# A change to a kernel

A Trainium2 kernel in raw Bass. Each change is traced through the code before it is run; then its result is given, and at the end why.

## The inputs

From the reference program:

~~~python
kernel_name = 'mk_macaron_d1_jaxref_r8_3f3598'
~~~

The reference program's inputs, by name, type and shape:

~~~text
L0_attn_x: float32 [2, 1024, 128]
L0_attn_q_w1: float32 [128, 128]
L0_attn_q_b1: float32 [128]
L0_attn_q_w2: float32 [128, 128]
L0_attn_q_b2: float32 [128]
L0_attn_k_w1: float32 [128, 128]
L0_attn_k_b1: float32 [128]
L0_attn_k_w2: float32 [128, 128]
L0_attn_k_b2: float32 [128]
L0_attn_v_w: float32 [128, 128]
L0_attn_v_b: float32 [128]
L0_attn_g_w: float32 [128, 128]
L0_attn_g_b: float32 [128]
L0_attn_p_w: float32 [128, 128]
L0_attn_p_b: float32 [128]
L0_ffn_cn_w1: float32 [128, 128]
L0_ffn_cn_b1: float32 [128]
L0_ffn_cn_w2: float32 [128, 64]
L0_ffn_cn_b2: float32 [64]
L0_ffn_cn_w3: float32 [64, 32]
L0_ffn_cn_b3: float32 [32]
L0_ffn_cn_w4: float32 [32, 1]
L0_ffn_cn_b4: float32 [1]
L0_ffn_gc_w1: float32 [128, 64]
L0_ffn_gc_b1: float32 [64]
L0_ffn_gc_w2: float32 [64, 32]
L0_ffn_gc_b2: float32 [32]
L0_ffn_gc_w3: float32 [32, 1]
L0_ffn_gc_b3: float32 [1]
L0_ffn_adaptive_range: float32 [1]
~~~

## The kernel

This version passes the check below.

~~~python
import concourse.bass as bass
import concourse.mybir as mybir
from concourse.alu_op_type import AluOpType as ALU
from contextlib import ExitStack
B, N, D, H = 2, 1024, 128, 16
HD = D // H
SLOTS = B * N // D
T = N // SLOTS
GROUPS, GS = 4, SLOTS // 4
GW = GS * D
CYCLES = 3
ITEMS = CYCLES * GROUPS
SCALE = HD ** -0.5
EPS = 1e-5
EXP_TOP = 2.0 ** 60
BASE_COUPLING = 0.1
EARLY = dict(ident=(0, 128), w1=(128, 256), w1t=(256, 384), vec=(384, 400), sel=(400, 402))
NET = dict(w2=(0, 64), w3=(64, 128), w4=(128, 132), gc1=(132, 196), gc2=(196, 228), gc3=(228, 229))
ATT = dict(q1=(0, 128), k1=(128, 256), v=(256, 384), g=(384, 512), q2=(512, 640), k2=(640, 768),
           p=(768, 896), mask=(896, 1024), ones=(1024, 1152))
VEC = dict(b1=0, b2=1, b3=2, q1=3, k1=4, v=5, b4=6, gc1=7, gc2=8, gc3=9, range=10)
ROWS = dict(g=0, q2=1, k2=2, p=3)
def width(table):
    return max(end for _, end in table.values())
def build(nc, x, early, net, att, rows, out):
    f32, bf16 = mybir.dt.float32, mybir.dt.bfloat16
    ACT = mybir.ActivationFunctionType
    scratch = nc.dram_tensor("x_mid_scratch", (B * N, D), f32).ap()
    with ExitStack() as ctx:
        def sb(name, shape, dt=f32):
            return ctx.enter_context(nc.sbuf_tensor(name, shape, dt))
        def sem(name):
            return ctx.enter_context(nc.semaphore(name))
        early_sb = sb("early_sb", [128, width(EARLY)])
        net_sb = sb("net_sb", [128, width(NET)])
        att_sb = sb("att_sb", [128, width(ATT)])
        rows_sb = sb("rows_sb", [3, 4 * D])
        def E(name):
            return early_sb[:, EARLY[name][0]:EARLY[name][1]]
        def W(name, parts=128):
            return net_sb[0:parts, NET[name][0]:NET[name][1]]
        def A(name):
            return att_sb[:, ATT[name][0]:ATT[name][1]]
        def vec(name, parts=128):
            at = EARLY["vec"][0] + VEC[name]
            return early_sb[0:parts, at:at + 1]
        ident = E("ident")
        derived = sb("derived", [128, 4])
        half_b4, half_gb3, range_07, range_03 = (derived[:, i:i + 1] for i in range(4))
        minus_half = sb("minus_half", [128, GS])
        ones_bf = sb("ones_bf", [128, 128], bf16)
        row_rest = sb("row_rest", [3, 4 * D])
        row_hi = sb("row_hi", [3, 4 * D], bf16)
        row_mid = sb("row_mid", [3, 4 * D], bf16)
        row_lo = sb("row_lo", [3, 4 * D], bf16)
        row_pick = sb("row_pick", [3, 4 * D])
        row_part = sb("row_part", [3, 4 * D])
        bias_rows = sb("bias_rows", [128, 4 * D], bf16)
        x_in = sb("x_in", [128, SLOTS, D])
        x_mid = sb("x_mid", [128, SLOTS, D])
        x_att = sb("x_att", [128, SLOTS, D])
        x_out = sb("x_out", [128, SLOTS, D])
        ln = sb("ln", [128, SLOTS, D])
        tln = sb("tln", [128, SLOTS, D])
        lnT = sb("lnT", [128, SLOTS * D])
        pq = sb("pq", [128, SLOTS, 2, D])
        pre = sb("pre", [128, SLOTS, D])
        rot = sb("rot", [128, SLOTS, D])
        token_sum = sb("token_sum", [128, 2, GROUPS, B])
        stats = sb("stats", [128, 3 * GROUPS, GS, 6])
        moments = sb("moments", [128, 3 * GROUPS, GS, 2])
        small = sb("small", [128, 3 * GROUPS, 4, GS])
        h1 = sb("h1", [128, 2, GW])
        h2 = sb("h2", [128, 2, GW // 2])
        h3 = sb("h3", [128, 2, GW // 4])
        tf = sb("tf", [128, 2 * ITEMS, GS])
        coef = sb("coef", [128, 2 * GROUPS, 16, GS])
        gf = sb("gf", [128, 2, 8])
        g2x = sb("g2x", [32, 2, 128])
        alpha = sb("alpha", [128, 2])
        h1q = sb("h1q", [128, B, SLOTS, T])
        h1k = sb("h1k", [128, B, SLOTS, T])
        vT = sb("vT", [128, B, SLOTS, T])
        gate = sb("gate", [128, SLOTS, D])
        qk = sb("qk", [128, 8, GS, D])
        am = sb("am", [128, B, D])
        ai = sb("ai", [128, B, D])
        zr = sb("zr", [128, B, D])
        zi = sb("zi", [128, B, D])
        mix = sb("mix", [128, B, D])
        og = sb("og", [128, H, SLOTS, HD])
        ogT = sb("ogT", [128, H, D])
        bank = [ctx.enter_context(nc.psum_tensor(f"bank{i}", [128, 512], f32)) for i in range(8)]
        trans_ps = bank[0:2]
        pq_ps = bank[2:4]
        l2_ps, l3_ps, l4_ps, gf_ps = bank[4:8]
        x_loaded = [sem(f"x_loaded{g}") for g in range(GROUPS)]
        early_loaded, net_loaded, att_loaded, rows_loaded = (
            sem(n) for n in ("early_loaded", "net_loaded", "att_loaded", "rows_loaded"))
        x_mid_stored, x_att_loaded, out_stored = (sem(n) for n in ("x_mid_stored", "x_att_loaded", "out_stored"))
        consts_ready, signs_ready, bias_rows_ready, pool_step, dve_step = (
            sem(n) for n in ("consts_ready", "signs_ready", "bias_rows_ready", "pool_step", "dve_step"))
        stats_ready, moments_ready, rstd_ready, ln_ready, tln_ready = (
            sem(n) for n in ("stats_ready", "moments_ready", "rstd_ready", "ln_ready", "tln_ready"))
        trans_done, trans_read, pq_done, pq_read = (
            sem(n) for n in ("trans_done", "trans_read", "pq_done", "pq_read"))
        coupling_ready, rot_ready, finish_coef_ready, twisted_ready = (
            sem(n) for n in ("coupling_ready", "rot_ready", "finish_coef_ready", "twisted_ready"))
        pre_ready, l2_done, gelu2_done, l3_done, gelu3_done, l4_done, tanh_done = (
            sem(n) for n in ("pre_ready", "l2_done", "gelu2_done", "l3_done", "gelu3_done", "l4_done", "tanh_done"))
        gf_pe, gf_act, x_mid_ready, x_out_ready = (sem(n) for n in ("gf_pe", "gf_act", "x_mid_ready", "x_out_ready"))
        proj1_done, proj1_read, qk_done, exp_done, clamp_done, log_done, soft_done = (
            sem(n) for n in ("proj1_done", "proj1_read", "qk_done", "exp_done", "clamp_done", "log_done",
                             "soft_done"))
        a_done, am_ready, zsum_done, mix_ready, mixed_done, og_ready, proj_done, x_att_ready = (
            sem(n) for n in ("a_done", "am_ready", "zsum_done", "mix_ready", "mixed_done", "og_ready",
                             "proj_done", "x_att_ready"))
        def use_ln(f, g):
            return 24 * f + (0, 1, 3, 5)[g]
        def use_pre(f, s):
            return 24 * f + ((2, 4, 6, 7)[s] if s < GROUPS else GROUPS + s)
        def use_ln_att(g):
            return 16 + g
        def use_og(hg):
            return 20 + hg
        LN_SRC = [x_in, x_mid, x_att]
        def group(t, g):
            return t[:, GS * g:GS * g + GS]
        block = ctx.enter_context(nc.Block())
        @block.sync
        def _(sp):
            x_v = x.rearrange("(p s) f -> p s f", p=128)
            for g in range(GROUPS):
                sp.dma_start(group(x_in, g), x_v[:, GS * g:GS * g + GS, :]).then_inc(x_loaded[g], 16)
            sp.dma_start(rows_sb[:, :], rows).then_inc(rows_loaded, 16)
            sp.dma_start(att_sb[:, :], att).then_inc(att_loaded, 16)
            s_v = scratch.rearrange("(p s) f -> p s f", p=128)
            for g in range(GROUPS):
                sp.wait_ge(x_mid_ready, g + 1)
                sp.dma_start(s_v[:, GS * g:GS * g + GS, :], group(x_mid, g)).then_inc(x_mid_stored, 16)
            sp.wait_ge(x_mid_stored, 16 * GROUPS)
            for b in range(B):
                sp.dma_start(x_att[T * b:T * b + T, :, :],
                             scratch[N * b:N * b + N, :].rearrange("(h t) f -> t h f", t=T)
                             ).then_inc(x_att_loaded, 16)
            for g in range(GROUPS):
                sp.wait_ge(x_out_ready, g + 1)
                for b in range(B):
                    dst = out[N * b + GS * T * g:N * b + GS * T * (g + 1), :].rearrange("(h t) f -> t h f", t=T)
                    sp.dma_start(dst, x_out[T * b:T * b + T, GS * g:GS * g + GS, :]).then_inc(out_stored, 16)
            sp.wait_ge(out_stored, 16 * GROUPS * B)
        @block.gpsimd
        def _(pool):
            steps = [0]
            def then(ins):
                steps[0] += 1
                ins.then_inc(pool_step, 1)
                pool.wait_ge(pool_step, steps[0])
            def rstd(n, apply):
                mv, o = moments[:, n], small[:, n]
                pool.wait_ge(moments_ready, n + 1)
                nc.gpsimd.tensor_scalar(o[:, 0], mv[:, :, 0], -1.0, 0.0, ALU.mult, ALU.add)
                then(nc.gpsimd.tensor_scalar(o[:, 1], mv[:, :, 1], 1.0, EPS, ALU.mult, ALU.add))
                then(nc.gpsimd.tensor_tensor(o[:, 2], o[:, 1], minus_half[:, :], ALU.pow))
                ins = nc.gpsimd.tensor_tensor(o[:, 3], o[:, 2], o[:, 0], ALU.mult)
                ins.then_inc(rstd_ready, 1)
                if apply:
                    pool.wait_ge(rstd_ready, n + 1)
                    layer, g = divmod(n, GROUPS)
                    for j in range(GS):
                        last = nc.gpsimd.tensor_scalar(ln[:, GS * g + j], LN_SRC[layer][:, GS * g + j],
                                                       o[:, 2, j:j + 1], o[:, 3, j:j + 1], ALU.mult, ALU.add)
                    last.then_inc(ln_ready, 1)
            def rotate(f, g):
                pool.wait_ge(coupling_ready, ITEMS * f + g + 1)
                for j in range(GS):
                    at = GS * g + j
                    last = nc.gpsimd.tensor_scalar(rot[:, at], pq[:, at, 0], coef[:, GROUPS * f + g, 0, j:j + 1],
                                                   -1.0, ALU.mult, ALU.mult)
                then(last)
                nc.gpsimd.tensor_tensor(group(rot, g), group(rot, g), group(pq, g)[:, :, 1],
                                        ALU.add).then_inc(rot_ready, 1)
            def scale_twisted(f, g):
                pool.wait_ge(tln_ready, GROUPS * f + g + 1)
                pool.wait_ge(finish_coef_ready, GROUPS * f + g + 1)
                for j in range(GS):
                    t = tln[:, GS * g + j]
                    last = nc.gpsimd.tensor_scalar(t, t, coef[:, GROUPS * f + g, 12, j:j + 1], 0.0,
                                                   ALU.mult, ALU.add)
                last.then_inc(twisted_ready, 1)
            nc.gpsimd.memset(minus_half[:, :], -0.5)
            nc.gpsimd.memset(ones_bf[:, :], 1.0)
            then(nc.gpsimd.memset(bias_rows[:, :], 0.0))
            rstd(0, apply=False)
            pool.wait_ge(early_loaded, 16)
            pool.wait_ge(rstd_ready, 1)
            for p in (0, 96):
                m = early_sb[p:p + 32, EARLY["w1t"][0]:EARLY["w1t"][1]]
                ins = nc.gpsimd.tensor_scalar(m, m, -1.0, 0.0, ALU.mult, ALU.add)
                ins.then_inc(signs_ready, 1)
            pool.wait_ge(signs_ready, 2)
            nc.gpsimd.tensor_scalar(half_b4, vec("b4"), 0.5, 0.0, ALU.mult, ALU.add)
            nc.gpsimd.tensor_scalar(half_gb3, vec("gc3"), 0.5, 0.0, ALU.mult, ALU.add)
            nc.gpsimd.tensor_scalar(range_07, vec("range"), 0.7, 0.0, ALU.mult, ALU.add)
            nc.gpsimd.tensor_scalar(range_03, vec("range"), 0.3, 0.0, ALU.mult, ALU.add).then_inc(consts_ready, 1)
            for g in range(1, GROUPS):
                rstd(g, apply=False)
            pool.wait_ge(rows_loaded, 16)
            then(nc.gpsimd.tensor_copy(row_hi[:, :], rows_sb[:, :]))
            then(nc.gpsimd.tensor_tensor(row_rest[:, :], rows_sb[:, :], row_hi[:, :], ALU.subtract))
            then(nc.gpsimd.tensor_copy(row_mid[:, :], row_rest[:, :]))
            then(nc.gpsimd.tensor_tensor(row_rest[:, :], row_rest[:, :], row_mid[:, :], ALU.subtract))
            then(nc.gpsimd.tensor_scalar(row_pick[:, :], row_hi[:, :], ident[0:3, 0:1], 0.0, ALU.mult, ALU.add))
            then(nc.gpsimd.tensor_scalar(row_part[:, :], row_mid[:, :], ident[0:3, 1:2], 0.0, ALU.mult, ALU.add))
            then(nc.gpsimd.tensor_tensor(row_pick[:, :], row_pick[:, :], row_part[:, :], ALU.add))
            then(nc.gpsimd.tensor_scalar(row_part[:, :], row_rest[:, :], ident[0:3, 2:3], 0.0, ALU.mult, ALU.add))
            nc.gpsimd.tensor_tensor(bias_rows[0:3, :], row_pick[:, :], row_part[:, :],
                                    ALU.add).then_inc(bias_rows_ready, 1)
            pool.wait_ge(bias_rows_ready, 1)
            for g in range(GROUPS):
                rotate(0, g)
            for g in range(GROUPS):
                scale_twisted(0, g)
                if g >= 1:
                    rstd(GROUPS + g - 1, apply=True)
            rstd(2 * GROUPS - 1, apply=True)
            for g in range(GROUPS):
                rstd(2 * GROUPS + g, apply=True)
            for g in range(GROUPS):
                rotate(1, g)
            for g in range(GROUPS):
                scale_twisted(1, g)
        @block.scalar
        def _(act):
            act.dma_start(early_sb[:, :], early).then_inc(early_loaded, 16)
            act.dma_start(net_sb[:, :], net).then_inc(net_loaded, 16)
            nc.scalar.preload_act_table_set("gelu_and_others")
            def take_transposed(use, dst, func=ACT.Identity, bias=0.0):
                act.wait_ge(trans_done, use + 1)
                nc.scalar.activation(dst, trans_ps[use % 2][:, :], func, bias=bias).then_inc(trans_read, 1)
            def gelu1(f, s):
                n = ITEMS * f + s
                if n >= 2:
                    act.wait_ge(l2_done, n - 1)
                take_transposed(use_pre(f, s), h1[:, n % 2], ACT.Gelu, vec("b1"))
            def gelu2(f, s):
                n = ITEMS * f + s
                act.wait_ge(l2_done, n + 1)
                if n >= 2:
                    act.wait_ge(l3_done, n - 1)
                nc.scalar.activation(h2[:, n % 2], l2_ps[:, 0:GW // 2], ACT.Gelu,
                                     bias=vec("b2")).then_inc(gelu2_done, 1)
            def gelu3(f, s):
                n = ITEMS * f + s
                act.wait_ge(l3_done, n + 1)
                if n >= 2:
                    act.wait_ge(l4_done, n - 1)
                nc.scalar.activation(h3[:, n % 2], l3_ps[:, 0:GW // 4], ACT.Gelu,
                                     bias=vec("b3")).then_inc(gelu3_done, 1)
            def tanh(f, s):
                n = ITEMS * f + s
                act.wait_ge(l4_done, n + 1)
                nc.scalar.activation(tf[:, n], l4_ps[:, 0:GS], ACT.Tanh, bias=half_b4, scale=0.5
                                     ).then_inc(tanh_done, 1)
            def take_ln(f, g):
                act.wait_ge(trans_done, use_ln(f, g) + 1)
                for b in range(B):
                    src = trans_ps[use_ln(f, g) % 2][:, :].rearrange("p (s b t) -> p b s t", s=GS, b=B)[:, b]
                    dst = lnT[:, GW * g:GW * g + GW].rearrange("p (s b t) -> p b s t", s=GS, b=B)[:, b]
                    last = nc.scalar.activation(dst, src, ACT.Identity, accum_out=token_sum[:, f, g, b:b + 1])
                last.then_inc(trans_read, 1)
            def take_pq(f, g):
                for half in range(2):
                    act.wait_ge(pq_done, 2 * (GROUPS * f + g) + half + 1)
                    at = GS * g + 2 * half
                    nc.scalar.activation(pq[:, at:at + 2].rearrange("p s k e -> p (s k e)"), pq_ps[half][:, :],
                                         ACT.Identity).then_inc(pq_read, 1)
            def twist(f, g):
                src = group(ln, g).rearrange("p s (q e) -> p s q e", q=4)
                dst = group(tln, g).rearrange("p s (q e) -> p s q e", q=4)
                nc.scalar.activation(dst[:, :, 0:4:3], src[:, :, 2:0:-1], ACT.Identity)
                nc.scalar.activation(dst[:, :, 1:3], src[:, :, 3::-3], ACT.Identity,
                                     scale=-1.0).then_inc(tln_ready, 1)
            def context_step(f, k):
                act.wait_ge(gf_pe, 3 * f + k + 1)
                if k == 0:
                    ins = nc.scalar.activation(gf[0:64, f, 2:4], gf_ps[0:64, 8:10], ACT.Gelu, bias=vec("gc1", 64),
                                               scale=1.0 / N)
                elif k == 1:
                    wide = gf_ps[0:32, 16:18].unsqueeze(2).to_broadcast([32, B, T])
                    ins = nc.scalar.activation(g2x[:, f, :].rearrange("p (b t) -> p b t", b=B), wide, ACT.Gelu,
                                               bias=vec("gc2", 32))
                else:
                    ins = nc.scalar.activation(gf[:, f, 6:7], gf_ps[:, 24:25], ACT.Tanh, bias=half_gb3, scale=0.5)
                ins.then_inc(gf_act, 1)
            def ffn(f):
                take_ln(f, 0)
                take_ln(f, 1)
                take_pq(f, 0)
                for k in range(ITEMS + 2):
                    if 1 <= k < ITEMS + 1:
                        gelu2(f, k - 1)
                    if k < ITEMS:
                        gelu1(f, k)
                    if k in (2, 3):
                        context_step(f, 2 * (k - 2))
                    if k >= 2:
                        tanh(f, k - 2)
                    if 1 <= k < ITEMS + 1:
                        gelu3(f, k - 1)
                    if k + 2 < GROUPS:
                        take_ln(f, k + 2)
                    if k + 1 < GROUPS:
                        take_pq(f, k + 1)
                    if k == 2:
                        context_step(f, 1)
                    if GROUPS <= k < 2 * GROUPS:
                        twist(f, k - GROUPS)
            act.wait_ge(early_loaded, 16)
            act.wait_ge(consts_ready, 1)
            ffn(0)
            for g in range(GROUPS):
                take_transposed(use_ln_att(g), lnT[:, GW * g:GW * g + GW])
                for i, (dst, bias) in enumerate(((h1q, vec("q1")), (h1k, vec("k1")), (vT, vec("v")), (gate, 0.0))):
                    act.wait_ge(proj1_done, 4 * g + i + 1)
                    if i == 3:
                        d, src = group(dst, g).rearrange("p s e -> p (s e)"), bank[2 + i][:, :]
                    else:
                        d = dst[:, :, GS * g:GS * g + GS, :].rearrange("p b s t -> p s b t")
                        src = bank[2 + i][:, :].rearrange("p (s b t) -> p s b t", s=GS, b=B)
                    nc.scalar.activation(d, src, ACT.Gelu, bias=bias).then_inc(proj1_read, 1)
            nc.scalar.preload_act_table_set("natural_log_exp_and_others")
            for n in range(8 + 2):
                if n < 8:
                    act.wait_ge(qk_done, n + 1)
                    e = qk[:, n].rearrange("p s e -> p (s e)")
                    nc.scalar.activation(e, bank[2 + n % 4][:, :], ACT.Exp).then_inc(exp_done, 1)
                if n >= 2:
                    act.wait_ge(clamp_done, n - 1)
                    e = qk[:, n - 2].rearrange("p s e -> p (s e)")
                    nc.scalar.activation(e, e, ACT.Ln, bias=1.0).then_inc(log_done, 1)
            nc.scalar.preload_act_table_set("gelu_and_others")
            for hg in range(GROUPS):
                take_transposed(use_og(hg), group(ogT, hg).rearrange("p h e -> p (h e)"))
            ffn(1)
        @block.vector
        def _(dve):
            steps = [0]
            def then(ins):
                steps[0] += 1
                ins.then_inc(dve_step, 1)
                dve.wait_ge(dve_step, steps[0])
            def bn_stats(n):
                layer, g = divmod(n, GROUPS)
                if layer == 0:
                    dve.wait_ge(x_loaded[g], 16)
                else:
                    dve.wait_ge((x_mid_ready, x_att_ready)[layer - 1], g + 1)
                for j in range(GS):
                    last = nc.vector.bn_stats(stats[:, n, j], LN_SRC[layer][:, GS * g + j])
                last.then_inc(stats_ready, 1)
                dve.wait_ge(stats_ready, n + 1)
                for j in range(GS):
                    last = nc.vector.bn_aggr(moments[:, n, j], stats[:, n, j])
                last.then_inc(moments_ready, 1)
            def normalise(g):
                dve.wait_ge(rstd_ready, g + 1)
                for j in range(GS):
                    last = nc.vector.tensor_scalar(ln[:, GS * g + j], x_in[:, GS * g + j],
                                                   small[:, g, 2, j:j + 1], small[:, g, 3, j:j + 1],
                                                   ALU.mult, ALU.add)
                last.then_inc(ln_ready, 1)
            def cf(f, g, a, b=None):
                c = coef[:, GROUPS * f + g]
                return c[:, a] if b is None else c[:, a:b]
            def coupling(f, s):
                n = ITEMS * f + s
                dve.wait_ge(tanh_done, n + 1)
                nc.vector.tensor_scalar(cf(f, s % GROUPS, s // GROUPS), tf[:, n], range_03, alpha[:, f:f + 1],
                                        ALU.mult, ALU.add).then_inc(coupling_ready, 1)
                dve.wait_ge(coupling_ready, n + 1)
            def update(f, s):
                cycle, g = divmod(s, GROUPS)
                coupling(f, s - GROUPS)
                if cycle == 2:
                    dve.wait_ge(rot_ready, GROUPS * f + g + 1)
                for j in range(GS):
                    at = GS * g + j
                    if cycle == 1:
                        turn, base = pq[:, at, 1], pq[:, at, 0]
                    else:
                        turn, base = rot[:, at], pre[:, at]
                    last = nc.vector.scalar_tensor_tensor(
                        pre[:, at], turn, cf(f, g, cycle - 1)[:, j:j + 1], base, ALU.mult, ALU.add)
                last.then_inc(pre_ready, 1)
                if cycle == 2:
                    nc.vector.tensor_tensor(cf(f, g, 3), cf(f, g, 0), cf(f, g, 1), ALU.mult)
                    then(nc.vector.tensor_tensor(cf(f, g, 4), cf(f, g, 0), cf(f, g, 1), ALU.add))
                    for row, src, by, plus in ((5, 3, -0.5, 0.5), (8, 3, -0.5, 0.5), (6, 4, 0.5, 0.0),
                                               (7, 4, -0.5, 0.0)):
                        nc.vector.tensor_scalar(cf(f, g, row), cf(f, g, src), by, plus, ALU.mult, ALU.add)
            def finish(f, g):
                src, dst = ((x_in, x_mid), (x_att, x_out))[f]
                coupling(f, 2 * GROUPS + g)
                c3 = cf(f, g, 2).unsqueeze(1).to_broadcast([128, 2, GS])
                then(nc.vector.tensor_tensor(cf(f, g, 9, 11), cf(f, g, 7, 9), c3, ALU.mult))
                nc.vector.tensor_tensor(cf(f, g, 11, 13), cf(f, g, 5, 7), cf(f, g, 9, 11),
                                        ALU.add).then_inc(finish_coef_ready, 1)
                dve.wait_ge(finish_coef_ready, GROUPS * f + g + 1)
                for j in range(GS):
                    at = GS * g + j
                    last = nc.vector.scalar_tensor_tensor(
                        dst[:, at], ln[:, at], cf(f, g, 11)[:, j:j + 1], src[:, at], ALU.mult, ALU.add)
                then(last)
                dve.wait_ge(twisted_ready, GROUPS * f + g + 1)
                nc.vector.tensor_tensor(group(dst, g), group(dst, g), group(tln, g),
                                        ALU.add).then_inc((x_mid_ready, x_out_ready)[f], 1)
            def ffn_cycles(f):
                dve.wait_ge(consts_ready, 1)
                dve.wait_ge(gf_act, 3 * f + 3)
                then(nc.vector.tensor_scalar(alpha[:, f:f + 1], gf[:, f, 6:7], range_07, BASE_COUPLING,
                                             ALU.mult, ALU.add))
                for s in range(GROUPS, ITEMS):
                    update(f, s)
            bn_stats(0)
            bn_stats(1)
            for g in range(GROUPS):
                normalise(g)
                if g + 2 < GROUPS:
                    bn_stats(g + 2)
            ffn_cycles(0)
            for g in range(GROUPS):
                finish(0, g)
                bn_stats(GROUPS + g)
            def mix_first(b):
                dve.wait_ge(a_done, b + 1)
                nc.vector.tensor_tensor(am[:, b], bank[6 + b][:, 0:D], A("mask"), ALU.mult).then_inc(am_ready, 1)
            def mix_second(b):
                dve.wait_ge(zsum_done, b + 1)
                nc.vector.tensor_scalar(zr[:, b], bank[6 + b][:, D:2 * D], float(D), None, ALU.add)
                dve.wait_ge(am_ready, b + 1)
                then(nc.vector.tensor_tensor(ai[:, b], am[:, b], ident, ALU.add))
                then(nc.vector.reciprocal(zi[:, b], zr[:, b]))
                nc.vector.tensor_tensor(mix[:, b], ai[:, b], zi[:, b], ALU.mult).then_inc(mix_ready, 1)
            dve.wait_ge(att_loaded, 16)
            for n in range(8 + 3):
                if n >= 3:
                    dve.wait_ge(log_done, n - 2)
                    e = qk[:, n - 3].rearrange("p s e -> p (s e)")
                    nc.vector.tensor_tensor(e, e, bank[2 + (n - 3) % 4][:, :], ALU.max).then_inc(soft_done, 1)
                if n < 8:
                    dve.wait_ge(exp_done, n + 1)
                    e = qk[:, n].rearrange("p s e -> p (s e)")
                    nc.vector.tensor_scalar(e, e, EXP_TOP, None, ALU.min).then_inc(clamp_done, 1)
                if n == 8:
                    mix_first(0)
                if n == 9:
                    mix_second(0)
            mix_first(1)
            mix_second(1)
            for g in range(GROUPS):
                dve.wait_ge(mixed_done, g + 1)
                nc.vector.tensor_tensor(og[:, :, GS * g:GS * g + GS, :].rearrange("p h j n -> p j h n"),
                                        bank[2 + g][:, :].rearrange("p (j h n) -> p j h n", j=GS, h=H),
                                        group(gate, g).rearrange("p j (h n) -> p j h n", h=H),
                                        ALU.mult).then_inc(og_ready, 1)
            dve.wait_ge(x_att_loaded, 16 * B)
            for hg in range(GROUPS):
                dve.wait_ge(proj_done, hg + 1)
                r = group(x_att, hg).rearrange("p h e -> p (h e)")
                nc.vector.tensor_tensor(r, bank[2 + hg][:, :], r, ALU.add).then_inc(x_att_ready, 1)
                bn_stats(2 * GROUPS + hg)
            ffn_cycles(1)
            for g in range(GROUPS):
                finish(1, g)
        @block.tensor
        def _(pe):
            def transpose_group(use, tiles):
                if use >= 2:
                    pe.wait_ge(trans_read, use - 1)
                for j, tile in enumerate(tiles):
                    last = nc.tensor.transpose(trans_ps[use % 2][:, D * j:D * j + D], tile, ident)
                last.then_inc(trans_done, 1)
            def transpose_ln(layer, g, use):
                pe.wait_ge(ln_ready, GROUPS * layer + g + 1)
                transpose_group(use, [ln[:, GS * g + j] for j in range(GS)])
            def products_pq(f, g):
                pe.wait_ge(trans_read, use_ln(f, g) + 1)
                for half in range(2):
                    if f or g:
                        pe.wait_ge(pq_read, 2 * (GROUPS * f + g) + half - 1)
                    for j in range(2):
                        at = D * (GS * g + 2 * half + j)
                        last = nc.tensor.matmul(pq_ps[half][:, 2 * D * j:2 * D * (j + 1)], lnT[:, at:at + D],
                                                early_sb[:, EARLY["w1"][0]:EARLY["w1t"][1]],
                                                start=True, stop=True)
                    last.then_inc(pq_done, 1)
            def transpose_pre(f, s):
                cycle, g = divmod(s, GROUPS)
                if cycle == 0:
                    pe.wait_ge(pq_read, 2 * (GROUPS * f + g) + 2)
                    tiles = [pq[:, GS * g + j, 0] for j in range(GS)]
                else:
                    pe.wait_ge(pre_ready, 2 * GROUPS * f + s - GROUPS + 1)
                    tiles = [pre[:, GS * g + j] for j in range(GS)]
                transpose_group(use_pre(f, s), tiles)
            def layer2(f, s):
                n = ITEMS * f + s
                pe.wait_ge(trans_read, use_pre(f, s) + 1)
                if n:
                    pe.wait_ge(gelu2_done, n)
                if n == ITEMS:
                    pe.wait_ge(x_att_ready, 3)
                for half in range(2):
                    last = nc.tensor.matmul(l2_ps[64 * half:64 * half + 64, 0:GW // 2], W("w2"),
                                            h1[:, n % 2, GW // 2 * half:GW // 2 * (half + 1)],
                                            start=True, stop=True)
                last.then_inc(l2_done, 1)
            def layer3(f, s):
                n = ITEMS * f + s
                pe.wait_ge(gelu2_done, n + 1)
                if n:
                    pe.wait_ge(gelu3_done, n)
                if n == ITEMS:
                    pe.wait_ge(x_att_ready, 4)
                for half in range(2):
                    last = nc.tensor.matmul(l3_ps[64 * half:64 * half + 64, 0:D], W("w3"),
                                            h2[:, n % 2, D * half:D * half + D], start=True, stop=True)
                last.then_inc(l3_done, 1)
            def layer4(f, s):
                n = ITEMS * f + s
                pe.wait_ge(gelu3_done, n + 1)
                if n:
                    pe.wait_ge(tanh_done, n)
                nc.tensor.matmul(l4_ps[:, 0:GS], h3[:, n % 2], W("w4"), start=True, stop=True).then_inc(l4_done, 1)
            def context_step(f, k):
                if k == 0:
                    pe.wait_ge(trans_read, use_ln(f, GROUPS - 1) + 1)
                    for g in range(GROUPS):
                        ins = nc.tensor.matmul(gf_ps[0:64, 8:10], W("gc1"), token_sum[:, f, g],
                                               start=(g == 0), stop=(g == GROUPS - 1))
                else:
                    pe.wait_ge(gf_act, 3 * f + k)
                    if k == 1:
                        ins = nc.tensor.matmul(gf_ps[0:32, 16:18], W("gc2", 64), gf[0:64, f, 2:4],
                                               start=True, stop=True)
                    else:
                        ins = nc.tensor.matmul(gf_ps[:, 24:25], g2x[:, f], W("gc3", 32), start=True, stop=True)
                ins.then_inc(gf_pe, 1)
            def ffn(f):
                transpose_ln(2 * f, 0, use_ln(f, 0))
                transpose_ln(2 * f, 1, use_ln(f, 1))
                products_pq(f, 0)
                for k in range(ITEMS + 2):
                    if k < ITEMS:
                        transpose_pre(f, k)
                    if k in (2, 3):
                        context_step(f, 2 * (k - 2))
                    if k >= 2:
                        layer4(f, k - 2)
                    if 1 <= k < ITEMS + 1:
                        layer3(f, k - 1)
                    if k + 2 < GROUPS:
                        transpose_ln(2 * f, k + 2, use_ln(f, k + 2))
                    if k + 1 < GROUPS:
                        products_pq(f, k + 1)
                    if k == 2:
                        context_step(f, 1)
                    if k < ITEMS:
                        layer2(f, k)
            def biased(dst, row, tiles, weights):
                bias = bias_rows[:, D * ROWS[row]:D * ROWS[row] + D].unsqueeze(1).to_broadcast([128, GS, D])
                nc.tensor.matmul(dst[:, :].rearrange("p (j e) -> p j e", j=GS), ones_bf[:, :], bias,
                                 start=True, stop=False, skip_group_check=True)
                for j, tile in enumerate(tiles):
                    last = nc.tensor.matmul(dst[:, D * j:D * j + D], tile, weights, start=False,
                                            stop=(j == GS - 1), skip_group_check=True)
                return last
            pe.wait_ge(early_loaded, 16)
            pe.wait_ge(net_loaded, 16)
            pe.wait_ge(signs_ready, 2)
            ffn(0)
            pe.wait_ge(gelu2_done, ITEMS)
            pe.wait_ge(gelu3_done, ITEMS)
            pe.wait_ge(att_loaded, 16)
            pe.wait_ge(bias_rows_ready, 1)
            for g in range(GROUPS):
                transpose_ln(1, g, use_ln_att(g))
                pe.wait_ge(trans_read, use_ln_att(g) + 1)
                for i, name in enumerate(("q1", "k1", "v")):
                    if g:
                        pe.wait_ge(proj1_read, 4 * (g - 1) + i + 1)
                    nc.tensor.matmul(bank[2 + i][:, :], A(name), lnT[:, GW * g:GW * g + GW],
                                     start=True, stop=True).then_inc(proj1_done, 1)
                if g:
                    pe.wait_ge(proj1_read, 4 * g)
                biased(bank[5], "g", [lnT[:, D * (GS * g + j):D * (GS * g + j + 1)] for j in range(GS)],
                       A("g")).then_inc(proj1_done, 1)
            def softplus_inputs(i):
                b, u = divmod(i, 2)
                for x_, (h, row) in enumerate(((h1q, "q2"), (h1k, "k2"))):
                    n = 2 * i + x_
                    if i < 2:
                        pe.wait_ge(proj1_read, 4 * (GROUPS - 1) + n + 1)
                    else:
                        pe.wait_ge(soft_done, n - 3)
                    tiles = [h[:, b, 8 * u + 2 * j:8 * u + 2 * j + 2, :].rearrange("p s t -> p (s t)")
                             for j in range(GS)]
                    biased(bank[2 + n % 4], row, tiles, A(row)).then_inc(qk_done, 1)
            def product_qk(i):
                b, u = divmod(i, 2)
                pe.wait_ge(soft_done, 2 * i + 2)
                if i == 0:
                    pe.wait_ge(tanh_done, ITEMS)
                for j in range(GS):
                    last = nc.tensor.matmul(bank[6 + b][:, 0:D], qk[:, 2 * i + 1, j], qk[:, 2 * i, j],
                                            start=(u == 0 and j == 0), stop=(u == 1 and j == GS - 1))
                if u == 1:
                    last.then_inc(a_done, 1)
            def z_sum(b):
                pe.wait_ge(am_ready, b + 1)
                nc.tensor.matmul(bank[6 + b][:, D:2 * D], A("ones"), am[:, b], start=True,
                                 stop=True).then_inc(zsum_done, 1)
            softplus_inputs(0)
            softplus_inputs(1)
            product_qk(0)
            softplus_inputs(2)
            product_qk(1)
            softplus_inputs(3)
            z_sum(0)
            product_qk(2)
            product_qk(3)
            z_sum(1)
            for g in range(GROUPS):
                pe.wait_ge(soft_done, 4 + g + 1)
                pe.wait_ge(mix_ready, B)
                for j in range(GS):
                    for b in range(B):
                        last = nc.tensor.matmul(bank[2 + g][T * b:T * b + T, D * j:D * j + D],
                                                vT[:, b, GS * g + j, :], mix[:, b], start=True, stop=True)
                last.then_inc(mixed_done, 1)
            pe.wait_ge(og_ready, GROUPS)
            def transpose_og(hg):
                transpose_group(use_og(hg), [og[:, GS * hg + j].rearrange("p j n -> p (j n)") for j in range(GS)])
            transpose_og(0)
            for hg in range(GROUPS):
                if hg + 1 < GROUPS:
                    transpose_og(hg + 1)
                pe.wait_ge(trans_read, use_og(hg) + 1)
                biased(bank[2 + hg], "p", [ogT[:, GS * hg + j] for j in range(GS)], A("p")).then_inc(proj_done, 1)
            pe.wait_ge(x_att_ready, 2)
            ffn(1)
def kernel(**inputs):
    import numpy as np
    import concourse.bacc as bacc
    from concourse import mybir as mb
    from concourse.bass_utils import run_bass_kernel_spmd
    a = {k.replace("L0_", "", 1): np.asarray(v) for k, v in inputs.items()}
    early = np.zeros((128, width(EARLY)), np.float32)
    net = np.zeros((128, width(NET)), np.float32)
    att = np.zeros((128, width(ATT)), np.float32)
    def put(dst, table, name, value, row=0, col=0):
        c = table[name][0] + col
        dst[row:row + value.shape[0], c:c + value.shape[1]] = value
    put(early, EARLY, "ident", np.eye(128, dtype=np.float32))
    w1 = a["ffn_cn_w1"]
    put(early, EARLY, "w1", w1)
    put(early, EARLY, "w1t", np.concatenate([w1[64:96], w1[96:128], w1[0:32], w1[32:64]]))
    for b in range(B):
        early[T * b:T * b + T, EARLY["sel"][0] + b] = 1.0 / N
    columns = dict(b1=(a["ffn_cn_b1"], 1), b2=(a["ffn_cn_b2"], 2), b3=(a["ffn_cn_b3"], 4),
                   q1=(a["attn_q_b1"], 1), k1=(a["attn_k_b1"], 1), v=(a["attn_v_b"], 1), b4=(a["ffn_cn_b4"], 128),
                   gc1=(a["ffn_gc_b1"], 1), gc2=(a["ffn_gc_b2"], 1), gc3=(a["ffn_gc_b3"], 128),
                   range=(a["ffn_adaptive_range"], 128))
    for name, (value, times) in columns.items():
        v = np.tile(value, times)
        early[0:v.shape[0], EARLY["vec"][0] + VEC[name]] = v
    put(net, NET, "w2", a["ffn_cn_w2"])
    for i in range(2):
        put(net, NET, "w3", a["ffn_cn_w3"], 64 * i, 32 * i)
    for i, slot in enumerate((0, 2, 1, 3)):
        put(net, NET, "w4", a["ffn_cn_w4"], 32 * i, slot)
    for i in (1, 2, 3):
        put(net, NET, f"gc{i}", a[f"ffn_gc_w{i}"])
    for name, key in dict(q1="q_w1", k1="k_w1", v="v_w", g="g_w", q2="q_w2", k2="k_w2", p="p_w").items():
        put(att, ATT, name, a["attn_" + key].T)
    put(att, ATT, "mask", np.kron(np.eye(H), np.full((HD, HD), SCALE)).astype(np.float32))
    put(att, ATT, "ones", np.ones((128, 128), np.float32))
    rows = np.tile(np.concatenate([a["attn_g_b"], a["attn_q_b2"], a["attn_k_b2"], a["attn_p_b"]])[None], (3, 1))
    arrays = dict(x=np.ascontiguousarray(a["attn_x"].reshape(B * N, D)), early=early, net=net, att=att,
                  rows=np.ascontiguousarray(rows))
    nc = bacc.Bacc("TRN2", target_bir_lowering=False, num_devices=1)
    args = [nc.dram_tensor(f"in_{k}", v.shape, mb.dt.from_np(v.dtype), kind="ExternalInput").ap()
            for k, v in arrays.items()]
    out = nc.dram_tensor("out_x", (B * N, D), mb.dt.float32, kind="ExternalOutput").ap()
    build(nc, *args, out)
    r = run_bass_kernel_spmd(nc, [{f"in_{k}": v for k, v in arrays.items()}], core_ids=[0])
    return r.results[0]["out_x"].reshape(B, N, D)
~~~

## The check

Each version is built for the chip and then run in the instruction-level simulator with its race detector on. The run must end, and the outputs must be finite and agree with the reference within bounds. A version can fail by a data race, a semaphore race, a deadlock, NaN or inf, wrong values, a read of memory that it has not written, or a refusal by the build. The simulator fills memory that was never written with NaN and refuses most reads of bytes that still belong to an earlier tile. The race detector takes semaphore waits and drains, with what follows from them, as order. Queue order serves between TensorE's matmuls and transposes, except in the row-tile case below; on another engine it does not order a compute instruction's write after an earlier compute instruction's read, whatever the distance. It also counts as data races, when nothing orders them, two engines on one PSUM bank and 32-partition quadrant, reads included; two matmuls from different row tiles of one tiling mode into one bank and quadrant; and two Pool instructions in which different Q7 cores both read or both write the same 16 partitions, the cores being counted from each operand's start partition. A wait on an engine's compute instruction covers its earlier compute instructions. Most reads of SBUF or PSUM bytes last written under another tensor's name are refused, padding included.

## Change 1, to the kernel above

~~~diff
--- before.py
+++ after.py
@@ -98,8 +98,8 @@
         early_loaded, net_loaded, att_loaded, rows_loaded = (
             sem(n) for n in ("early_loaded", "net_loaded", "att_loaded", "rows_loaded"))
         x_mid_stored, x_att_loaded, out_stored = (sem(n) for n in ("x_mid_stored", "x_att_loaded", "out_stored"))
-        consts_ready, signs_ready, bias_rows_ready, pool_step, dve_step = (
-            sem(n) for n in ("consts_ready", "signs_ready", "bias_rows_ready", "pool_step", "dve_step"))
+        ones_ready, consts_ready, signs_ready, bias_rows_ready, pool_step, dve_step = (
+            sem(n) for n in ("ones_ready", "consts_ready", "signs_ready", "bias_rows_ready", "pool_step", "dve_step"))
         stats_ready, moments_ready, rstd_ready, ln_ready, tln_ready = (
             sem(n) for n in ("stats_ready", "moments_ready", "rstd_ready", "ln_ready", "tln_ready"))
         trans_done, trans_read, pq_done, pq_read = (
@@ -189,20 +189,9 @@
                                                    ALU.mult, ALU.add)
                 last.then_inc(twisted_ready, 1)
             nc.gpsimd.memset(minus_half[:, :], -0.5)
-            nc.gpsimd.memset(ones_bf[:, :], 1.0)
+            nc.gpsimd.memset(ones_bf[:, :], 1.0).then_inc(ones_ready, 1)
             then(nc.gpsimd.memset(bias_rows[:, :], 0.0))
             rstd(0, apply=False)
-            pool.wait_ge(early_loaded, 16)
-            pool.wait_ge(rstd_ready, 1)
-            for p in (0, 96):
-                m = early_sb[p:p + 32, EARLY["w1t"][0]:EARLY["w1t"][1]]
-                ins = nc.gpsimd.tensor_scalar(m, m, -1.0, 0.0, ALU.mult, ALU.add)
-                ins.then_inc(signs_ready, 1)
-            pool.wait_ge(signs_ready, 2)
-            nc.gpsimd.tensor_scalar(half_b4, vec("b4"), 0.5, 0.0, ALU.mult, ALU.add)
-            nc.gpsimd.tensor_scalar(half_gb3, vec("gc3"), 0.5, 0.0, ALU.mult, ALU.add)
-            nc.gpsimd.tensor_scalar(range_07, vec("range"), 0.7, 0.0, ALU.mult, ALU.add)
-            nc.gpsimd.tensor_scalar(range_03, vec("range"), 0.3, 0.0, ALU.mult, ALU.add).then_inc(consts_ready, 1)
             for g in range(1, GROUPS):
                 rstd(g, apply=False)
             pool.wait_ge(rows_loaded, 16)
@@ -317,6 +306,14 @@
                     if GROUPS <= k < 2 * GROUPS:
                         twist(f, k - GROUPS)
             act.wait_ge(early_loaded, 16)
+            for dst, src, by in ((half_b4, "b4", 0.5), (half_gb3, "gc3", 0.5), (range_07, "range", 0.7),
+                                 (range_03, "range", 0.3)):
+                ins = nc.scalar.activation(dst, vec(src), ACT.Identity, scale=by)
+            ins.then_inc(consts_ready, 1)
+            for p in (0, 96):
+                m = early_sb[p:p + 32, EARLY["w1t"][0]:EARLY["w1t"][1]]
+                ins = nc.scalar.activation(m, m, ACT.Identity, scale=-1.0)
+            ins.then_inc(signs_ready, 1)
             act.wait_ge(consts_ready, 1)
             ffn(0)
             for g in range(GROUPS):
@@ -475,6 +472,9 @@
                 finish(1, g)
         @block.tensor
         def _(pe):
+            def keep_warm(free_bank, times):
+                for _ in range(times):
+                    nc.tensor.matmul(free_bank[:, 0:128], ones_bf[:, :], ones_bf[:, :], start=True, stop=True)
             def transpose_group(use, tiles):
                 if use >= 2:
                     pe.wait_ge(trans_read, use - 1)
@@ -576,9 +576,11 @@
                     last = nc.tensor.matmul(dst[:, D * j:D * j + D], tile, weights, start=False,
                                             stop=(j == GS - 1), skip_group_check=True)
                 return last
+            pe.wait_ge(ones_ready, 1)
+            keep_warm(gf_ps, 50)
             pe.wait_ge(early_loaded, 16)
             pe.wait_ge(net_loaded, 16)
-            pe.wait_ge(signs_ready, 2)
+            pe.wait_ge(signs_ready, 1)
             ffn(0)
             pe.wait_ge(gelu2_done, ITEMS)
             pe.wait_ge(gelu3_done, ITEMS)
~~~

### Trace

1. The hunks, in order.
 - Semaphore list: a new semaphore `ones_ready`; nothing else in that line changes.
 - Pool prologue: the `ones_bf` memset now increments `ones_ready`. Removed are `pool.wait_ge(early_loaded, 16)`, `pool.wait_ge(rstd_ready, 1)`, the two sign flips of `w1t` at partitions 0 and 96 with their wait on `signs_ready`, and the four `derived` columns with `consts_ready`.
 - Scalar prologue: the four `derived` columns and the two sign flips appear as activations, with one `consts_ready` and one `signs_ready` increment.
 - PE: new `keep_warm`, writing `free_bank[:, 0:128]`.
 - PE prologue: wait on `ones_ready`, 50 matmuls into `gf_ps` (bank 7), and `signs_ready` waited at 1 instead of 2.

2. Semaphore `ones_ready`. It has one increment, on the Pool memset of `ones_bf`, and one wait, `pe.wait_ge(ones_ready, 1)`. No other increment can meet that wait. The total number of semaphores stays below the 256 on the core, of which some are reserved.

3. `keep_warm(gf_ps, 50)`. The operands are `ones_bf[:, :]` [128,128] bf16 for both sides, and the output is 128 fp32 columns, 512 bytes of bank 7, on all four quadrants. Is `ones_bf` written first? The memset carries the increment that PE waits for, so yes. Each matmul has `start=True, stop=True`, so nothing is accumulated.

4. Does bank 7 conflict with a later user? The next writer is `context_step(f, 0)`: four matmuls into `gf_ps[0:64, 8:10]`, K=128, beginning with `start=(g == 0)`. That is the same engine and the same full row span, and queue order serves there. Its `start` clears the bits of the bank in quadrants 0 and 1, so the stale 128.0 values are overwritten. At k=1 the K=64 matmul comes after `pe.wait_ge(gf_act, 3 * f + k)`; that increment follows the ACT read, which waited on `gf_pe`, which covers the warm-up matmuls. At k=2 the K=32 matmul has the same chain through `gf_act`. ACT first reads bank 7 after `act.wait_ge(gf_pe, 1)`. The attention phase reuses bank 7 only after `tanh_done` and later waits. No conflict arises in bank 7.

5. The `derived` columns on ScalarE. Each reads a `[128,1]` column of `early_sb` after `act.wait_ge(early_loaded, 16)` and writes a column of `derived`: `Identity(0.5 * b4 + 0)`, `0.5 * gc3`, `0.7 * range`, `0.3 * range`. The same values as before. The increment sits on the fourth, and a wait on an engine's compute instruction covers its earlier compute instructions. ACT itself waits `consts_ready >= 1` before using `half_b4` as a bias. DVE waits `dve.wait_ge(consts_ready, 1)` in `ffn_cycles` before `range_07` and `range_03`. These readers are covered.

6. The sign flips on ScalarE. `m` is `early_sb[0:32, 256:384]`, then `[96:128, 256:384]`, in place, scale -1.0. The start partitions 0 and 96 are equal for input and output. The two touch disjoint partitions. `signs_ready` becomes 1 after the second, which covers the first, so PE's wait at 1 is the right total; a single increment exists. PE's first `w1t` read is in `products_pq(0, 0)`, after that wait. The data are the same as before.

7. Pool without `pool.wait_ge(rstd_ready, 1)`. Inside `rstd(n, apply=False)` the last operation writes `small[:, n, 3]`, and the next trip works on `small[:, n+1]`, disjoint bytes. For n=1 the ops read `moments[:, 1]` after `moments_ready >= 2`. DVE waits `rstd_ready >= g + 1` itself. `minus_half` is covered by the `then` on the `bias_rows` memset, which has earlier Pool work behind it. That wait can go.

8. Pool without `pool.wait_ge(early_loaded, 16)`. Which remaining Pool instructions read `early_sb`? The row-splitting section does: `row_pick` reads `ident[0:3, 0:1]`, `row_part` reads `ident[0:3, 1:2]`, then `ident[0:3, 2:3]`. `ident = E("ident")` is `early_sb[:, 0:128]`, whose bytes come from the DMA `act.dma_start(early_sb[:, :], early).then_inc(early_loaded, 16)`.

9. Does another wait reach that DMA's completion? Pool's waits before the first `ident` read are: `pool_step` (its own), `moments_ready` at 1 to 4, and `rows_loaded` at 16. `rows_loaded` belongs to a DMA issued from SP. The Trainium skill, in its DMA page, says two DMAs are not ordered by queue or engine and that the completion semaphore is what orders them.

10. Could `moments_ready` carry it? It is incremented by DVE in `bn_stats(0..3)`. DVE up to that point waits only on `x_loaded[g]`, `stats_ready` and `rstd_ready` (in `normalise(0)` and `normalise(1)`). `rstd_ready` comes from Pool, which no longer waits on `early_loaded`. DVE's first contact with ACT's prologue is `consts_ready` in `ffn_cycles(0)`, after `bn_stats(3)`. So no chain leads from `early_loaded` to Pool here. `rotate(0, 0)` does wait on `coupling_ready`, but that comes after the `ident` reads.

11. Would the bytes be there in time anyway? `early` is 128 x 402 x 4 = 205,824 bytes issued first on the ACT queue, while Pool must first see all four x groups through DVE and then `rows`. The values are likely landed, so NaN from unwritten memory is unlikely. Timing is not order for the detector, though: a DMA write to `early_sb[0:3, 0:3]` and Pool reads of it have no wait between them.

12. The remaining Pool code: `rotate`, `scale_twisted` and `bias_rows` touch no other part of `early_sb`. `bias_rows_ready` still guards PE's biased matmuls.

13. Weighing: the warm-up, the ScalarE constants and the semaphore counts all close. The one fault is the lost wait on `early_loaded` in Pool, whose `ident` reads depended on it as well as the removed work. It is unordered on every schedule, so the forecast is a data race on `early_sb`. A read of unwritten memory is the lesser alternative, should the load be slow.

Verdict before the run: it fails with a data race (chance of passing: 4 in 100).

### Result

The version failed with a data race.

~~~text
RaceCondition: Single-core race (core 0)
READ(early_sb) without proper synchronization with prior op WRITE(early_sb) that updates early_loaded to 16, but this READ only waited on early_loaded >= 0. The prior op is SDMA packets on HWDGE queue of Activation (qActDynamicHW) engines 0,1,2,3,4,5,6,7,8,9,10,11,12,13,14,15 (#0 on engine 0).
Prior Instruction I-337 : ACT DMACopy out=[dt.float32@early_sb_set:[[402, 128], [1, 402]]] in=[dt.float32@in_early_set:[[402, 128], [1, 402]]] queue=qActDynamicHW mode=Copy oob_is_err=True cce_op=AluOpType.bypass single_packet=False ant_dge_precooked=True  update:S[early_loaded]+=16
Current Instruction I-125 :  PL TensorScalarPtr wait:S[pool_step]>=13 out=[dt.float32@row_pick_set:[[512, 3], [1, 512]]] in=[dt.bfloat16@row_hi_set:[[512, 3], [1, 512]], dt.float32@early_sb_set:[[402, 3], [1, 1]], 0] op0=AluOpType.mult reverse0=False op1=AluOpType.add reverse1=False apply_transpose=False is_tensor_scalar_addr=False is_scalar_tensor_tensor=False is_tensor_tensor_scan=False negate_second_output=False  update:S[pool_step]++1
~~~

## Trying a fix

Steps 8 to 10 found this fault. I-125, with `pool_step` at 13, is step 8's `row_pick` read of `ident`; I-337 is its load, which Pool waited for only at 0. Pool needs `early_loaded` at 16 before that read; beside the `rows_loaded` wait it also covers both `row_part` reads.

~~~diff
--- before.py
+++ after.py
@@ -195,4 +195,5 @@
             for g in range(1, GROUPS):
                 rstd(g, apply=False)
+            pool.wait_ge(early_loaded, 16)
             pool.wait_ge(rows_loaded, 16)
             then(nc.gpsimd.tensor_copy(row_hi[:, :], rows_sb[:, :]))
~~~

The wait covers all three Pool reads of `ident`, and the load is issued first on ACT with no wait before it, so no deadlock arises. The semaphore still totals 16. ScalarE's sign flips touch columns 256 to 383, apart from `ident`. DVE meets the load through `consts_ready`, PE waits itself, and bank 7's warm-up precedes its users in order. A smaller risk is a fault that the first one hid in the moved activations. Chance of passing: 94 in 100.

The patched version passed the check.

The run confirms the added wait and, in the simulator only, the rest of change 1, whose hunks no run tested alone; the patched version was not run on a chip. The patch cures the fault. It gives up the overlap of the `early` load with the four row steps from `row_hi` to the second `row_rest`, which read no byte of `early_sb`; a wait directly before `row_pick` would keep it.

## Why change 1 failed

The rule is from the DMA page of the Trainium skill: data has landed only once the full completion count has arrived. Before the change, the `early_loaded` wait for the sign flips stood earlier on the same Pool stream and so covered the `ident` reads too. A chip has no other order here either, so a late load would put stale selectors into `bias_rows`; likely rare, not run.

The trace in hindsight. The forecast was right, by the right cause; steps 8 to 10 decided it. Step 11's guess that the load has likely landed by then rests on timing and stays open; the run only shows that the order is missing. The patched version shows, for the simulator, that the warm-up matmuls in bank 7, the constants and flips on ScalarE and `signs_ready` at 1 together do not fail the check, as steps 3 to 6 held.

To carry over. When work moves from one engine to another and its wait goes with it, list every later read or write of the bytes which that wait covered, on the old engine and on any engine ordered only through it, aliases such as `ident` included. Each needs some wait that leads back to the load.
